# A change to a kernel

A Trainium2 kernel in raw Bass. Each change is traced through the code before it is run; then its result is given, and at the end why.

## The inputs

From the reference program:

~~~python
kernel_name = 'mk_prb_d2_jaxref_r8_5a176e'
~~~

The reference program's inputs, by name, type and shape:

~~~text
L0_attn_x: float32 [8, 256, 128]
L0_attn_norm_g: float32 [128]
L0_attn_norm_b: float32 [128]
L0_attn_f_Win: float32 [512, 128]
L0_attn_f_convw: float32 [256, 1, 4]
L0_attn_f_convb: float32 [256]
L0_attn_f_Wx: float32 [40, 256]
L0_attn_f_Wdt: float32 [256, 8]
L0_attn_f_bdt: float32 [256]
L0_attn_f_Alog: float32 [256, 16]
L0_attn_f_D: float32 [256]
L0_attn_f_Wout: float32 [128, 256]
L0_attn_b_Win: float32 [512, 128]
L0_attn_b_convw: float32 [256, 1, 4]
L0_attn_b_convb: float32 [256]
L0_attn_b_Wx: float32 [40, 256]
L0_attn_b_Wdt: float32 [256, 8]
L0_attn_b_bdt: float32 [256]
L0_attn_b_Alog: float32 [256, 16]
L0_attn_b_D: float32 [256]
L0_attn_b_Wout: float32 [128, 256]
L0_ffn_W1: float32 [8, 128, 512]
L0_ffn_b1: float32 [8, 512]
L0_ffn_W2: float32 [8, 512, 128]
L0_ffn_b2: float32 [8, 128]
L0_ffn_Wr: float32 [128, 8]
L0_ffn_br: float32 [8]
L0_ffn_gamma: float32 [128]
L0_ffn_beta: float32 [128]
L1_attn_norm1_w: float32 [128]
L1_attn_norm2_w: float32 [128]
L1_attn_g_wq: float32 [128, 128]
L1_attn_g_kv_down: float32 [128, 32]
L1_attn_g_k_up: float32 [32, 32]
L1_attn_g_v_up: float32 [32, 32]
L1_attn_g_wo: float32 [128, 128]
L1_attn_l_wq: float32 [128, 128]
L1_attn_l_wk: float32 [128, 32]
L1_attn_l_wv: float32 [128, 32]
L1_attn_l_wo: float32 [128, 128]
L1_ffn_Wg: float32 [128, 8]
L1_ffn_W1: float32 [8, 128, 512]
L1_ffn_W2: float32 [8, 512, 128]
~~~

## The kernel

This version passes the check below. Parts that the changes do not touch are left out, as marked.

~~~python
from contextlib import ExitStack
import concourse.bass as bass
from concourse import mybir
from concourse.bass import ds
F32 = mybir.dt.float32
BF16 = mybir.dt.bfloat16
F16 = mybir.dt.float16
U32 = mybir.dt.uint32
ALU = mybir.AluOpType
ACT = mybir.ActivationFunctionType
AX = mybir.AxisListType
P = 128
D = 128
SEQS, SEQ = 8, 256
TOK = SEQS * SEQ
TILES = TOK // P
INNER = 256
HALVES = INNER // P
STATES = 16
RANK = 8
TAPS = 4
LN_EPS = 1e-5
RMS_EPS = 1e-6
EXPERTS = 8
HIDDEN = 512
CHUNKS = HIDDEN // P
HEADS, KV, HD = 16, 4, 8
GROUP = HEADS // KV
LAT = 32
WINDOW = 32
VW = 32
CAP = SEQ // EXPERTS
COLS = 512
PAIRS = TOK // COLS
STEPS = 2 * PAIRS
ALL = STEPS * STATES
UNITS = 2 * HALVES
DEEP = 3
DRIVES = 3
B_RING = 4
AHEAD = 3
C_BANKS = 2
PAIRS0 = 2 * SEQS
GROUPS = 2 * SEQS // 2
GT = TILES // 4
QH, KH = GT * HEADS, GT * KV
RING = 4
NPAR = TAPS + 3 + STATES
XROWS = 3 * 2 * STATES + RANK
DT_ROW = 3 * 2 * STATES
PACK = HIDDEN + CHUNKS + HIDDEN
PACK1 = 2 * HIDDEN
MASKED = -30000.0
SIGNALS = [
    "x_loaded0", "x_loaded1", "x_loaded2", "x_loaded3", "consts_loaded", "mamba_weights_loaded", "gate_weights_loaded", "l1_weights_loaded",
    "expert_loaded0", "expert_loaded1", "expert_loaded2", "expert_loaded3", "out_stored",
    "halfconst",
    "spread_ready", "a_ready", "a_exp", "diag_ready", "zero_cols",
    "ln_sum", "ln_centred", "ln_squared", "ln_sum2", "ln_var", "ln_pow", "ln_done", "ln_turned", "ln_copied",
    "side_ready", "side_free",
    "u_copied", "conv_tap", "u_ready", "z_ready", "hi_ready", "mid_ready",
    "bc_part", "bc_ready", "dtr_ready", "dt_abs", "dt_exp", "dt_ln", "dt_ready", "dtu_ready",
    "b_spread", "b_copied", "c_spread", "decay_ready", "drive_ready", "scan_done", "hc_ready", "y_added",
    "gated", "acc_added",
    "pool_mean", "gate_step", "gate_act", "index_ready", "cw_ready",
    "bias_ready", "moe_bias", "e0_up", "e0_gelu", "e0_down", "e0_added", "ln0_step", "ln0_var", "ln0_pow", "ln0_added",
# ... lines 67 to 73 left out
def timeline():
    def events(words):
        names = [word.rstrip("0123456789") for word in words.split()]
        return [(name, *(int(c) for c in word[len(name):])) for name, word in zip(names, words.split())]
    order = events("A00 S00 A01 S01 B00 A02 S02 B01 C00 A03 S03 B02 C01 T00 B03 C02 T01 C03 T02 T03 "
                   "gate0 gate1 gate2 bias up0")
    readers = list(order)
    tensor = {5: "T10", 6: "u00 T11", 7: "u01 T12", 8: "z00 T13", 9: "z01", 11: "x0", 13: "dt00", 15: "dt01"}
    others = {0: "A10 A11", 1: "A12 A13", 2: "S10 S11", 3: "S12 S13 B10 B11", 4: "C10 C11 B12 B13", 5: "T10 C12 C13",
              6: "u00 T11", 7: "u01 T12", 8: "z00 T13", 9: "z01", 10: "setup", 11: "x0", 12: "mid0", 13: "dt00"}
    for p in range(PAIRS0):
        if p + 1 < PAIRS0:
            order.append(("up", p + 1))
        order += events(tensor.get(p, "")) + [("down", p)]
        readers.append(("hidden", p))
        if p == PAIRS0 - 1:
            readers += events("dt01 rates")
        readers += [("down", p)] + events(others.get(p, ""))
    start = len(order)
    for g in range(STEPS):
        slots = {}
        if g:
            slots[7] = ("finish", g - 1)
        if g + 1 < STEPS:
            slots.update({0: ("u", g + 1, 0), 2: ("u", g + 1, 1), 5: ("z", g + 1, 0), 6: ("z", g + 1, 1), 9: ("x", g + 1),
                          10: ("mid", g + 1), 11: ("dt", g + 1, 0), 13: ("dt", g + 1, 1)})
        for j in range(STATES):
            order.append(("spread", g * STATES + j))
            if j in slots:
                order.append(slots[j])
            order.append(("state", g * STATES + j))
    order += [("end",)] + [("finish", STEPS - 1)] + events("T20 T21 T22 T23")
    rest = [ev for ev in order[start:] if ev[0] != "spread"]
    k = 0
    while k + 1 < len(rest):
        if rest[k][0] != "state" and rest[k + 1][0] == "state":
            rest[k], rest[k + 1] = rest[k + 1], rest[k]
            k += 1
        k += 1
    last = rest.index(("end",))
    rest[last:] = events("A20 S20 A21 S21") + [("end",)] + events("A22 B20 C20 S22 B21 C21") + \
        [("finish", STEPS - 1)] + events("T20 A23 S23 T21 B22 C22 T22 B23 C23 T23")
    return order, readers + rest
ORDER, READERS = timeline()
STAGE = {kind: {ev: n for n, ev in enumerate(ev for ev in (ORDER if kind == "T" else READERS) if ev[0] == kind)}
         for kind in "ASBCT"}
SIDE = {ev: n for n, ev in enumerate(ev for ev in ORDER if ev[0] in ("gate", "u", "z", "x", "dt", "finish"))}
def attention_timeline():
    slots = {}
    def put(at, *ev):
        slots.setdefault(at, []).append(ev)
# ... lines 125 to 145 left out
BLOCKS = ((0, 0), (1, 1), (0, 1))
UNITS1 = 2 * SEQS * len(BLOCKS) * KV // 2
AT_ORDER, AT_READERS = attention_timeline()
FILL = AT_READERS[:AT_READERS.index(("unit", 0))]
assert set(FILL) == set(AT_ORDER[:len(FILL)])
AT_ORDER, AT_READERS = AT_ORDER[len(FILL):], AT_READERS[len(FILL):]
LATER = FILL[4:]
FILL_AT = {e: LATER[2 * (e - 1):2 * e if e < EXPERTS - 1 else None] for e in range(1, EXPERTS)}
TURN = {ev: n for n, ev in enumerate(ev for ev in FILL + AT_ORDER if ev[0] in ("turn", "back"))}
PREP = {ev: n for n, ev in enumerate(ev for ev in FILL + AT_ORDER if ev[0] in ("T", "L", "Q", "K", "O1", "O2"))}
def build(nc, a, out):
    with ExitStack() as ctx:
        def sb(name, shape, dt=F32):
            return ctx.enter_context(nc.sbuf_tensor(name, shape, dt))
        sem = {name: ctx.enter_context(nc.semaphore(name)) for name in SIGNALS}
        ps = ctx.enter_context(nc.psum_tensor("ps", [P, 8, 512], F32))
# ... lines 162 to 171 left out
        ident = sb("ident", [P, P])
        cols = sb("cols", [P, 4])
        par = sb("par", [P, 2, HALVES, NPAR])
        diagD = sb("diagD", [P, 2, HALVES, P])
# ... lines 176 to 179 left out
        def sb(name, shape, dt=F32):
            return l0.enter_context(nc.sbuf_tensor(name, shape, dt))
# ... lines 182 to 187 left out
        u_s = sb("u_s", [P, 2, HALVES, COLS])
        z_s = sb("z_s", [P, 2, HALVES, COLS])
        dt = sb("dt", [P, 2, HALVES, COLS])
        dtu = sb("dtu", [P, 2, HALVES, COLS])
        dt_a = sb("dt_a", [P, COLS])
        dt_b = sb("dt_b", [P, COLS])
        dtr = sb("dtr", [P, COLS])
        bc = sb("bc", [96, 2, COLS], BF16)
        bc_rest = sb("bc_rest", [96, COLS])
        bc_mid = sb("bc_mid", [96, COLS], BF16)
        b_sb = sb("b_sb", [P, B_RING, COLS])
        w_r = sb("w_r", [P, EXPERTS])
        br = sb("br", [SEQS, EXPERTS])
        b2 = sb("b2", [EXPERTS, D])
        gb = sb("gb", [P, 2, D])
        small = sb("small", [SEQS, 16, EXPERTS])
        iota8 = sb("iota8", [SEQS, EXPERTS])
        pooled = sb("pooled", [P, SEQS])
        index = sb("index", [SEQS, EXPERTS], U32)
        ones8 = sb("ones8", [SEQS, P])
        cwT = sb("cwT", [EXPERTS, SEQS])
        wdiag = sb("wdiag", [SEQS, SEQS, 2])
        cw = sb("cw", [P, 2 * SEQS])
        seqstat = sb("seqstat", [P, 2, 4, 2])
        e0 = ExitStack()
        wbuf = e0.enter_context(nc.sbuf_tensor("wbuf", [P, RING, PACK], F32))
        hT = e0.enter_context(nc.sbuf_tensor("hT", [P, 2, CHUNKS, SEQ], F32))
        e0.close()
        drive = sb("drive", [P, DRIVES * HALVES, COLS])
        decay = sb("decay", [P, DEEP * HALVES, COLS])
        h = sb("h", [P, UNITS, COLS])
        hc = sb("hc", [P, DEEP * HALVES, COLS])
        yg = sb("yg", [P, HALVES, COLS])
        l0.close()
        def sb(name, shape, dt=F32):
            return ctx.enter_context(nc.sbuf_tensor(name, shape, dt))
        rope = sb("rope", [P, 2, 2, 2 * D])
        rope_k = sb("rope_k", [P, 2, 2, GT * KV * HD])
        masks = sb("masks", [P, 3, P], F16)
        ident16 = sb("ident16", [P, P], F16)
        w_q = sb("w_q", [P, 2, D])
        w_kvd = sb("w_kvd", [P, LAT])
        w_kvu = sb("w_kvu", [LAT, 2 * KV * HD])
        w_kv = sb("w_kv", [P, 2 * KV * HD])
        w_o = sb("w_o", [P, 2, D])
        w_g = sb("w_g", [P, EXPERTS])
        tri = sb("tri", [P, 2, P], F16)
        iota32 = sb("iota32", [P, CAP])
# ... lines 236 to 241 left out
        ks = sb("ks", [P, 2, KH, 4, HD], F16)
        qT = sb("qT", [P, 2, GROUP, SEQ], F16)
        kT = sb("kT", [P, 2, SEQ], F16)
        v_ring = sb("v_ring", [P, 2, GT, KV, VW])
        avT = sb("avT", [P, 2, COLS])
        den = sb("den", [P, 2, HEADS])
        latT = sb("latT", [LAT, TOK])
        route = sb("route", [P, 6, TILES, EXPERTS])
        rstat = sb("rstat", [P, 4, TILES])
        mask16 = sb("mask16", [P, TILES, EXPERTS], F16)
        slot = sb("slot", [P, TILES, EXPERTS, CAP])
        slotT = sb("slotT", [P, 2, TILES, P])
        xe = sb("xe", [P, SEQS, EXPERTS, CAP])
        eo = slot[:].rearrange("p t e c -> p (t e c)")[:, 0:SEQS * 2 * D].rearrange("p (b s d) -> p b s d", b=SEQS, s=2)
        probs = sb("probs", [P, 3, KV, COLS])
        wbuf1 = sb("wbuf1", [P, RING, PACK1])
        hT1 = probs[:].rearrange("p n g c -> p (n g c)")[:, 0:2 * CHUNKS * SEQ].rearrange("p (r c n) -> p r c n", r=2, c=CHUNKS)
        heads = moe
        B_BANK, C_BANK, Y_BANK, SIDE_BANK = 0, 1, 3, 7
        PREP_BANK, TURN_BANK, AV_BANK = 6, 7, 4
        BACK_BANK = TURN_BANK
        side = ps[:, SIDE_BANK, :]
        block = ctx.enter_context(nc.Block())
        def after(eng, name, count):
            if not (isinstance(count, int) and count <= 0):
                eng.wait_ge(sem[name], count)
        def seqs(t):
            return t.rearrange("p (b t) -> p b t", t=SEQ)
        @block.sync
        def _(sp):
            for k in range(4):
                rows = slice(4 * k, 4 * k + 4)
                sp.dma_start(x_sb[:, rows], a["x"].rearrange("(t p) d -> p t d", p=P)[:, rows]) \
                    .then_inc(sem[f"x_loaded{k}"], 16)
            sp.dma_start(ident[:], a["ident"]).then_inc(sem["consts_loaded"], 16)
            sp.dma_start(cols[:], a["cols"]).then_inc(sem["consts_loaded"], 16)
            sp.dma_start(par[:], a["par"]).then_inc(sem["consts_loaded"], 16)
# ... lines 279 to 309 left out
        def _(pool):
# ... lines 311 to 313 left out
            def drive_state(N):
                for half in range(HALVES):
                    after(pool, "b_copied", N + 1)
                    after(pool, "scan_done", 2 * (N - DRIVES) + half + 1)
                    pool.tensor_tensor(drive[:, 2 * (N % DRIVES) + half], dtu[:, N // STATES % 2, half], b_sb[:, N % B_RING], ALU.mult) \
                        .then_inc(sem["drive_ready"], 1)
            for ev in READERS:
                if ev[0] == "B":
                    rows = slice(4 * ev[2], 4 * ev[2] + 4)
                    pool.wait_ge(sem["ln_var"], STAGE["B"][ev] + 1)
                    pool.tensor_tensor(stat[:, 3, rows], stat[:, 2, rows], halfc[:, rows], ALU.pow).then_inc(sem["ln_pow"], 1)
                elif ev[:2] == ("C", 2):
                    rows = slice(4 * ev[2], 4 * ev[2] + 4)
                    pool.wait_ge(sem["ln_pow"], STAGE["B"]["B", 2, ev[2]] + 1)
                    pool.wait_ge(sem["ln_centred"], STAGE["A"]["A", 2, ev[2]] + 1)
                    pool.tensor_tensor(xn[:, rows], xm[:, rows], stat[:, 3, rows].unsqueeze(2).broadcast_to([P, 4, D]), ALU.mult) \
                        .then_inc(sem["ln_done"], 1)
                elif ev[0] == "state":
                    N = ev[1]
                    if N == 0:
                        pool.wait_ge(sem["dtu_ready"], HALVES)
                        pool.wait_ge(sem["e0_down"], PAIRS0)
                        for first in range(DRIVES - 1):
                            drive_state(first)
                    M = N + DRIVES - 1
                    if M < ALL:
                        if M % STATES == 0:
                            pool.wait_ge(sem["dtu_ready"], HALVES * (M // STATES + 1))
                        drive_state(M)
                elif ev[0] == "dt":
# ... lines 344 to 350 left out
                elif ev[0] == "down" and ev[1] % 2:
                    b = ev[1] // 2
                    pool.wait_ge(sem["ln0_var"], b + 1)
                    pool.tensor_tensor(seqstat[:, b % 2, 3], seqstat[:, b % 2, 2], halfc[:, 0:2], ALU.pow) \
                        .then_inc(sem["ln0_pow"], 1)
            pool.wait_ge(sem["ln_done"], STAGE["C"]["C", 2, 3] + 1)
            pool.memset(v_ring[:], 0.0).then_inc(sem["ones_ready"], 1)
            pool.wait_ge(sem["ones_ready"], 1)
# ... lines 359 to 365 left out
        def _(act):
            act.preload_act_table_set("natural_log_exp_and_others")
            def norm_part(ev):
                kind, use, k = ev
                rows, toks = slice(4 * k, 4 * k + 4), slice(k * 512, (k + 1) * 512)
                if kind == "S":
                    act.wait_ge(sem["ln_centred"], STAGE["A"]["A", use, k] + 1)
                    act.activation(sq[:, rows], xm[:, rows], ACT.Square).then_inc(sem["ln_squared"], 1)
                elif kind == "T":
                    act.wait_ge(sem["ln_turned"], STAGE["T"][ev] + 1)
                    if use != 1:
                        act.activation(xnT[:, toks], ps[:, k], ACT.Copy).then_inc(sem["ln_copied"], 1)
                    else:
                        act.activation(xmT[:, toks], ps[:, 6], ACT.Identity,
                                       scale=cols[:, 0:1], bias=cols[:, 1:2]).then_inc(sem["ln_copied"], 1)
            def gelu(p):
                after(act, "e0_down", p - 1)
                for c in range(CHUNKS):
                    act.wait_ge(sem["e0_up"], 2 * p + c // 2 + 1)
                    act.activation(hT[:, p % 2, c], ps[:, 2 * (p % 2) + c // 2, (c % 2) * SEQ:(c % 2 + 1) * SEQ], ACT.Gelu,
                                   bias=wbuf[:, p % RING, HIDDEN + c:HIDDEN + c + 1]).then_inc(sem["e0_gelu"], 1)
            def side_part(ev):
                kind, g, half = (*ev, 0)[:3]
# ... lines 389 to 396 left out
                elif kind == "z" and half == 0:
                    after(act, "gated", HALVES * (g - 1))
                    act.activation(z_s[:, g % 2, 0], side, ACT.Copy).then_inc(sem["side_free"], 1)
                elif kind == "z":
                    act.activation(z_s[:, g % 2, 1], side, ACT.Silu).then_inc(sem["side_free"], 1)
                    act.wait_ge(sem["side_free"], SIDE["z", g, 0] + 1)
                    act.activation(z_s[:, g % 2, 0], z_s[:, g % 2, 0], ACT.Silu).then_inc(sem["z_ready"], 1)
                    act.wait_ge(sem["conv_tap"], 3 * HALVES * (g + 1))
                    act.activation(u_s[:, g % 2], conv[:], ACT.Silu).then_inc(sem["u_ready"], 1)
                    if g:
                        act.preload_act_table_set("natural_log_exp_and_others")
                elif kind == "x":
                    act.activation(dtr[DT_ROW:DT_ROW + RANK], ps[DT_ROW:DT_ROW + RANK, SIDE_BANK], ACT.Copy) \
                        .then_inc(sem["dtr_ready"], 1)
                    after(act, "c_spread", STATES * (g - 1))
                    act.activation(bc[:, g % 2], ps[0:96, SIDE_BANK], ACT.Copy).then_inc(sem["hi_ready"], 1)
                else:
                    n = HALVES * g + half
# ... lines 415 to 424 left out
            def mid(g):
                act.wait_ge(sem["side_free"], SIDE["x", g] + 1)
                after(act, "bc_ready", g)
                act.activation(bc_mid[:], bc_rest[:], ACT.Copy).then_inc(sem["mid_ready"], 1)
            def copy_b(N):
                after(act, "b_spread", N + 1)
                after(act, "drive_ready", 2 * (N - B_RING) + 2)
                act.activation(b_sb[:, N % B_RING], ps[:, B_BANK], ACT.Copy).then_inc(sem["b_copied"], 1)
            def state(N):
                g, j = N // STATES, N % STATES
                lo = 0 if g >= PAIRS else 1
                if j == 0:
                    act.wait_ge(sem["dt_ready"], HALVES * (g + 1))
                    act.wait_ge(sem["a_ready"], 1)
                if N == 0:
                    for first in range(AHEAD):
                        copy_b(first)
                for half in range(HALVES):
                    turned = N - PAIRS * STATES
                    if N == 0:
                        act.wait_ge(sem["zero_cols"], 1)
                    elif 0 <= turned < DEEP:
                        act.wait_ge(sem["zero_cols"], 2 + 2 * turned + half)
                    after(act, "scan_done", 2 * (N - DEEP) + half + 1)
                    act.activation(seqs(decay[:, 2 * (N % DEEP) + half])[:, :, lo:lo + SEQ - 1],
                                   seqs(dt[:, g % 2, half])[:, :, lo:lo + SEQ - 1],
                                   ACT.Exp, scale=negA[:, g // PAIRS, half, j:j + 1]).then_inc(sem["decay_ready"], 1)
                    if half == 0 and N + AHEAD < ALL:
                        copy_b(N + AHEAD)
            def gate():
                act.wait_ge(sem["gate_step"], 2)
                act.activation(small[:, 2], small[:, 1], ACT.Exp).then_inc(sem["gate_act"], 1)
                act.wait_ge(sem["gate_step"], 6)
                act.activation(small[:, 9, 0:1], small[:, 8, 0:1], ACT.Exp).then_inc(sem["gate_act"], 1)
            for ev in READERS:
                if ev[0] == "state":
                    state(ev[1])
                elif ev[0] in ("u", "z", "x", "dt"):
                    side_part(ev)
                elif ev[0] in "ASBCT":
                    norm_part(ev)
                elif ev[0] == "mid":
                    mid(ev[1])
# ... lines 468 to 474 left out
            def prepare(ev):
# ... lines 476 to 479 left out
                if kind == "rms":
                    if l:
                        act.wait_ge(sem["prep_free"], PREP["O2", k] + 1)
                    else:
                        act.wait_ge(sem["ln_done"], STAGE["C"]["C", 2, k] + 1)
                    act.activation(sq[:, rows], (acc if l else xn)[:, rows], ACT.Square).then_inc(sem["rms_sq"], 1)
                elif kind == "T":
# ... lines 487 to 509 left out
                elif kind == "split":
                    act.wait_ge(sem["qk_normed"], G + 1)
                    if G >= 2:
                        act.wait_ge(sem["turn_q"], TURN["turn", 2 * G - 3, 2] + 1)
                    act.activation(qs[:, r, :, 0:2], qk[:, r, 0:QH].unsqueeze(2).broadcast_to([P, QH, 2, HD]), ACT.Copy) \
                        .then_inc(sem["qk_hi"], 1)
# ... lines 516 to 545 left out
            def exps(U):
                t = U // 2
                heads_u = slice(2 * (U % 2), 2 * (U % 2) + 2)
                act.wait_ge(sem["scores_ready"], U + 1)
                after(act, "av_done", t - 2)
                if t >= 3 * SEQS and BLOCKS[t % 3] == (0, 1):
                    keys, width = slice(P - WINDOW, P), GROUP * WINDOW
                else:
                    keys, width = slice(0, P), COLS
                act.activation(probs[keys, t % 3, heads_u, 0:width], ps[keys, heads_u, 0:width], ACT.Exp,
                               scale=HD ** -0.5).then_inc(sem["probs_ready"], 1)
            def copy_av(n):
                act.wait_ge(sem["av_done"], 3 * (n // 2) + (3 if n % 2 else 1))
                if n >= 2:
                    act.wait_ge(sem["turn_q"], TURN["back", n - 2] + 1)
                act.activation(avT[:, n % 2], ps[:, AV_BANK + n % 2], ACT.Copy).then_inc(sem["av_copied"], 1)
            for ev in AT_READERS:
                if ev[0] == "unit":
                    exps(ev[1])
                elif ev[0] == "copy":
                    copy_av(ev[1])
                elif ev[0] not in ("turn", "back", "average"):
                    prepare(ev)
        @block.vector
        def _(dve):
            def setup():
                dve.wait_ge(sem["consts_loaded"], 48)
                dve.tensor_tensor(spreadf[:], ident[0:96, 0:32], ident[0:96, 32:64], ALU.add).then_inc(sem["spread_ready"], 1)
                dve.wait_ge(sem["spread_ready"], 1)
                dve.tensor_tensor(spread_w[:], spreadf[:], ident[0:96, 64:96], ALU.add).then_inc(sem["spread_ready"], 1)
                for dr in range(2):
                    for half in range(HALVES):
                        dve.tensor_scalar(diagD[:, dr, half], ident[:], par[:, dr, half, TAPS + 2:TAPS + 3], None,
                                          ALU.mult).then_inc(sem["diag_ready"], 1)
            def rates():
                dve.wait_ge(sem["a_exp"], 1)
                dve.tensor_scalar(negA[:], negA[:], -1.0, None, ALU.mult).then_inc(sem["a_ready"], 1)
                dve.wait_ge(sem["e0_down"], PAIRS0)
                zero_boundary(slice(0, DEEP * HALVES), 0)
            def norm_part(ev):
                kind, use, k = ev
                n = STAGE[kind][ev]
                rows = slice(4 * k, 4 * k + 4)
                src, dst = ((x_sb, xn), (xn, xm), (x_sb, xn))[use]
                def over(t):
                    return t.unsqueeze(2).broadcast_to([P, 4, D])
                if kind == "A":
                    if use == 0:
                        dve.wait_ge(sem[f"x_loaded{k}"], 16)
                    elif use == 1:
                        dve.wait_ge(sem["ln_done"], STAGE["C"]["C", 0, k] + 1)
                    else:
                        dve.wait_ge(sem["side_free"], SIDE["finish", PAIRS + k] + 1)
                    dve.tensor_reduce(stat[:, 0, rows], src[:, rows], AX.X, ALU.add).then_inc(sem["ln_sum"], 1)
                    dve.wait_ge(sem["ln_sum"], 2 * n + 1)
                    dve.tensor_scalar(stat[:, 1, rows], stat[:, 0, rows], 1.0 / D, None, ALU.mult).then_inc(sem["ln_sum"], 1)
                    dve.wait_ge(sem["ln_sum"], 2 * n + 2)
                    dve.tensor_tensor(xm[:, rows], src[:, rows], over(stat[:, 1, rows]), ALU.subtract) \
                        .then_inc(sem["ln_centred"], 1)
                elif kind == "B":
                    dve.wait_ge(sem["ln_squared"], STAGE["S"]["S", use, k] + 1)
                    dve.tensor_reduce(stat[:, 0, rows], sq[:, rows], AX.X, ALU.add).then_inc(sem["ln_sum2"], 1)
                    dve.wait_ge(sem["ln_sum2"], n + 1)
                    dve.tensor_scalar(stat[:, 2, rows], stat[:, 0, rows], 1.0 / D, LN_EPS, ALU.mult, ALU.add) \
                        .then_inc(sem["ln_var"], 1)
                elif kind == "C" and use < 2:
                    dve.wait_ge(sem["ln_pow"], STAGE["B"]["B", use, k] + 1)
                    dve.wait_ge(sem["ln_centred"], STAGE["A"]["A", use, k] + 1)
                    dve.tensor_tensor(dst[:, rows], xm[:, rows], over(stat[:, 3, rows]), ALU.mult).then_inc(sem["ln_done"], 1)
                elif kind == "T" and use == 0:
                    dve.wait_ge(sem["ln_copied"], STAGE["T"][ev] + 1)
                    dve.tensor_reduce(pooled[:, 2 * k:2 * k + 2], seqs(xnT[:, k * 512:(k + 1) * 512]), AX.X, ALU.add) \
                        .then_inc(sem["pool_mean"], 1)
            def side_part(ev):
                kind, g, half = (*ev, 0)[:3]
                dr = g // PAIRS
                if kind == "u":
# ... lines 623 to 625 left out
                    for k in range(1, TAPS):
                        if dr == 0:
                            to, of = slice(k, SEQ), slice(0, SEQ - k)
                        else:
                            to, of = slice(0, SEQ - k), slice(k, SEQ)
                        c = seqs(conv[:, half])[:, :, to]
                        after(dve, "conv_tap", 3 * n + k - 1)
                        dve.scalar_tensor_tensor(out=c, in0=seqs(u_raw[:, half])[:, :, of],
                                                 scalar=par[:, dr, half, TAPS - 1 - k:TAPS - k], in1=c,
                                                 op0=ALU.mult, op1=ALU.add).then_inc(sem["conv_tap"], 1)
                elif kind == "x":
                    dve.wait_ge(sem["hi_ready"], g + 1)
                    dve.tensor_tensor(bc_rest[:], ps[0:96, SIDE_BANK], bc[:, g % 2], ALU.subtract) \
                        .then_inc(sem["side_free"], 1)
                elif kind == "mid":
                    dve.wait_ge(sem["mid_ready"], g + 1)
                    dve.tensor_copy(bc[32:64, g % 2], bc_mid[32:64]).then_inc(sem["bc_part"], 1)
                    dve.tensor_tensor(bc[64:96, g % 2], bc_rest[64:96], bc_mid[64:96], ALU.subtract) \
                        .then_inc(sem["bc_ready"], 1)
                elif kind == "dt":
                    dve.wait_ge(sem["dt_ln"], HALVES * g + half + 1)
                    after(dve, "decay_ready", STATES * HALVES * (g - 1))
                    dve.tensor_tensor(dt[:, g % 2, half], dt_a[:], dt_b[:], ALU.add).then_inc(sem["dt_ready"], 1)
            def scan(N, half):
                q = 2 * N + half
                k = 2 * (N % 2) + half
                dve.wait_ge(sem["decay_ready"], q + 1)
                dve.wait_ge(sem["drive_ready"], q + 1)
                after(dve, "hc_ready", q - UNITS + 1)
                turn = slice(None, None, -1) if N // STATES >= PAIRS else slice(None)
                dve.tensor_tensor_scan(h[:, k, turn], decay[:, 2 * (N % DEEP) + half, turn], drive[:, 2 * (N % DRIVES) + half, turn], 0.0,
                                       ALU.mult, ALU.add).then_inc(sem["scan_done"], 1)
            def times_c(N, half):
                q = 2 * N + half
                k = 2 * (N % 2) + half
                dve.wait_ge(sem["scan_done"], q + 1)
                dve.wait_ge(sem["c_spread"], N + 1)
                after(dve, "y_added", q - DEEP * HALVES + 1)
                dve.tensor_tensor(hc[:, 2 * (N % DEEP) + half], h[:, k], ps[:, C_BANK + N % C_BANKS], ALU.mult).then_inc(sem["hc_ready"], 1)
            def zero_boundary(slots, col):
                dve.memset(decay[:, slots].rearrange("p k (b t) -> p k b t", t=SEQ)[:, :, :, col:col + 1], 0.0) \
                    .then_inc(sem["zero_cols"], 1)
            def state(N):
                if N == 0:
                    dve.wait_ge(sem["zero_cols"], 1)
                last = PAIRS * STATES - DEEP <= N < PAIRS * STATES
                scan(N, 0)
                if N:
                    times_c(N - 1, 1)
                if N > STATES and N % STATES == 4:
                    gate_y(N // STATES - 1)
                scan(N, 1)
                for half in range(HALVES):
                    if last:
                        dve.wait_ge(sem["scan_done"], 2 * N + half + 1)
                        zero_boundary(slice(2 * (N % DEEP) + half, 2 * (N % DEEP) + half + 1), SEQ - 1)
                times_c(N, 0)
            def gate_y(g):
                for half in range(HALVES):
                    dve.wait_ge(sem["y_added"], STATES * HALVES * (g + 1) - 1 + half)
                    if g:
                        dve.wait_ge(sem["side_ready"], SIDE["finish", g - 1] + 1)
                    dve.tensor_tensor(yg[:, half], ps[:, Y_BANK + 2 * (g % 2) + half], z_s[:, g % 2, half], ALU.mult) \
                        .then_inc(sem["gated"], 1)
            def finish(ev):
                g = ev[1]
                rows = slice(4 * (g % PAIRS), 4 * (g % PAIRS) + 4)
                dve.wait_ge(sem["side_ready"], SIDE[ev] + 1)
                if g >= PAIRS:
                    dve.wait_ge(sem["side_free"], SIDE["finish", g - PAIRS] + 1)
                else:
                    dve.wait_ge(sem["ln0_added"], SEQS)
                dve.tensor_tensor((x_sb if g >= PAIRS else acc)[:, rows], acc[:, rows],
                                  side.rearrange("p (t d) -> p t d", d=D), ALU.add).then_inc(sem["side_free"], 1)
            def gate():
                step = [0]
                def link(ins):
                    step[0] += 1
                    ins.then_inc(sem["gate_step"], 1)
                    dve.wait_ge(sem["gate_step"], step[0])
                s = small
                dve.wait_ge(sem["gate_weights_loaded"], 96)
                dve.wait_ge(sem["side_ready"], SIDE["gate", 0] + 1)
                dve.scalar_tensor_tensor(out=s[:, 0], in0=side[0:SEQS, 0:EXPERTS], scalar=1.0 / SEQ, in1=br[:],
                                         op0=ALU.mult, op1=ALU.add).then_inc(sem["side_free"], 1)
                dve.wait_ge(sem["side_free"], SIDE["gate", 0] + 1)
# ... lines 712 to 734 left out
            def gate_copy(k):
                dve.wait_ge(sem["side_ready"], SIDE["gate", k] + 1)
                if k == 1:
                    dve.tensor_copy(cwT[:], side[0:EXPERTS, 0:SEQS]).then_inc(sem["side_free"], 1)
                else:
                    dve.tensor_copy(cw[:], side[:, 0:2 * SEQS]).then_inc(sem["side_free"], 1)
# ... lines 741 to 753 left out
            def pair(p):
# ... lines 755 to 758 left out
                q = dt[:, 1, r, 0:SEQ].rearrange("p (t d) -> p t d", d=D)
                dve.wait_ge(sem["e0_down"], p + 1)
                after(dve, "e0_added", p)
                dve.scalar_tensor_tensor(out=m if k else rows, in0=ps[:, 4 + k, 0:2 * D].rearrange("p (t d) -> p t d", d=D),
                                         scalar=cw[:, p:p + 1], in1=rows, op0=ALU.mult, op1=ALU.add) \
                    .then_inc(sem["e0_added"], 1)
                if k == 0:
                    return
                st = seqstat[:, r]
                def over(t):
                    return t.unsqueeze(2).broadcast_to([P, 2, D])
                def link(k, ins):
                    ins.then_inc(sem["ln0_step"], 1)
                    dve.wait_ge(sem["ln0_step"], 8 * b + k)
                dve.wait_ge(sem["e0_added"], p + 1)
                link(1, dve.tensor_reduce(st[:, 0], m, AX.X, ALU.add))
                link(2, dve.tensor_scalar(st[:, 1], st[:, 0], 1.0 / D, None, ALU.mult))
# ... lines 776 to 875 left out
            def link(ins):
                step[0] += 1
                ins.then_inc(sem["r_dve"], 1)
                dve.wait_ge(sem["r_dve"], step[0])
            def per_expert(t):
                return t.unsqueeze(2).broadcast_to([P, TILES, EXPERTS])
# ... lines 882 to 908 left out
            def copy_turned(b, part):
                dve.wait_ge(sem["turn_q"], TURN["turn", b, part] + 1)
                if part == 0:
                    after(dve, "scores_ready", 6 * (b - 1))
                    ins = dve.tensor_copy(kT[:, b % 2], ps[:, TURN_BANK, 0:SEQ])
                else:
                    ins = dve.tensor_copy(qT[:, b % 2, :, (part - 1) * P:part * P],
                                          ps[:, TURN_BANK].rearrange("p (j n) -> p j n", n=P))
                ins.then_inc(sem["turn_copied"], 1)
            def fill(e):
                for ev in FILL_AT.get(e, ()):
                    if ev[0] == "turn":
                        copy_turned(ev[1], ev[2])
                    else:
                        prepare(ev)
            for e in range(EXPERTS):
                dve.wait_ge(sem["e_down"], e + 1)
                dve.tensor_copy(xe[:, :, e], ps[:, 4 + e % 2, 0:SEQ].rearrange("p (b c) -> p b c", c=CAP)).then_inc(sem["e_out"], 1)
                fill(e + 1)
            for k in range(4):
# ... lines 929 to 935 left out
            def head_out(n):
                o = ps[:, BACK_BANK].rearrange("p (j g d) -> p g j d", j=GROUP, g=KV)
                dve.wait_ge(sem["turn_q"], TURN["back", n] + 1)
                if n >= 2:
                    dve.wait_ge(sem["turn_copied"], TURN["back", n - 2] + 1)
                dve.reciprocal(den[:, n % 2].rearrange("p (g j) -> p g j", g=KV), o[:, :, :, HD]) \
                    .then_inc(sem["den_done"], 1)
                dve.wait_ge(sem["den_done"], n + 1)
                dve.tensor_tensor(heads[:, n % TILES].rearrange("p (g j d) -> p g j d", g=KV, j=GROUP),
                                  o[:, :, :, 0:HD],
                                  den[:, n % 2].rearrange("p (g j) -> p g j", g=KV).unsqueeze(3)
                                  .broadcast_to([P, KV, GROUP, HD]), ALU.mult).then_inc(sem["turn_copied"], 1)
# ... lines 948 to 955 left out
        def _(pe):
            def side_free(ev):
                after(pe, "side_free", SIDE[ev])
            pe.wait_ge(sem["consts_loaded"], 48)
            def norm_part(ev):
                _, use, k = ev
                pe.wait_ge(sem["ln_done"], STAGE["C"]["C", use, k] + 1)
                if use == 2:
                    pe.wait_ge(sem["b_copied"], ALL)
                    pe.wait_ge(sem["hc_ready"], HALVES * ALL)
                    pe.wait_ge(sem["gated"], HALVES * (STEPS - 1))
                if use == 1 and k:
                    pe.wait_ge(sem["ln_copied"], STAGE["T"]["T", 1, k - 1] + 1)
                bank = 6 if use == 1 else k
                for t in range(4):
                    last = pe.transpose(ps[:, bank, t * P:(t + 1) * P], (xm if use == 1 else xn)[:, 4 * k + t], ident[:])
                last.then_inc(sem["ln_turned"], 1)
                if use == 2 and k:
                    logits(k - 1)
            def logits(k):
                pe.wait_ge(sem["l1_weights_loaded"], 13 * 16)
                pe.wait_ge(sem["ln_copied"], STAGE["T"]["T", 2, k] + 1)
                for t in range(4 * k, 4 * k + 4):
                    last = pe.matmul(ps[:, 4, t * EXPERTS:(t + 1) * EXPERTS], xnT[:, t * P:(t + 1) * P], w_g[:],
                                     start=True, stop=True)
                return last
            def project(ev):
                kind, g, half = (*ev, 0)[:3]
                dr = g // PAIRS
                toks = slice((g % PAIRS) * COLS, (g % PAIRS + 1) * COLS)
                side_free(ev)
                if kind in "uz":
                    c = (kind == "z") * INNER + half * P
                    pe.wait_ge(sem["mamba_weights_loaded"], 64)
                    pe.wait_ge(sem["ln_copied"], STAGE["T"]["T", 1, g % PAIRS] + 1)
                    last = pe.matmul(side, w_in[:, dr, c:c + P], xmT[:, toks], start=True, stop=True)
                elif kind == "x":
                    pe.wait_ge(sem["u_ready"], g + 1)
                    for h2 in range(HALVES):
                        last = pe.matmul(ps[0:XROWS, SIDE_BANK], w_x[:, dr, h2], u_s[:, g % 2, h2],
                                         start=(h2 == 0), stop=(h2 == HALVES - 1))
                else:
                    pe.wait_ge(sem["dtr_ready"], g + 1)
                    last = pe.matmul(side, w_dt[DT_ROW:DT_ROW + RANK, dr, half * P:(half + 1) * P],
                                     dtr[DT_ROW:DT_ROW + RANK], start=True, stop=True)
                last.then_inc(sem["side_ready"], 1)
            def add_y(N):
                g = N // STATES
                if N % STATES == 0:
                    if N == 0:
                        pe.wait_ge(sem["e0_added"], PAIRS0)
                    after(pe, "gated", HALVES * (g - 1))
                    for half in range(HALVES):
                        pe.matmul(ps[:, Y_BANK + 2 * (g % 2) + half], diagD[:, g // PAIRS, half], u_s[:, g % 2, half],
                                  start=True, stop=True, skip_group_check=True)
                for half in range(HALVES):
                    pe.wait_ge(sem["hc_ready"], 2 * N + half + 1)
                    pe.matmul(ps[:, Y_BANK + 2 * (g % 2) + half], ident[:], hc[:, 2 * (N % DEEP) + half], start=False, stop=True,
                              skip_group_check=True).then_inc(sem["y_added"], 1)
            def spread_b(N):
                g, j = N // STATES, N % STATES
                if j == 0:
                    pe.wait_ge(sem["bc_ready"], g + 1)
                after(pe, "b_copied", N)
                pe.matmul(ps[:, B_BANK], spread_w[:, j:j + 1].broadcast_to([96, P]), bc[:, g % 2],
                          start=True, stop=True).then_inc(sem["b_spread"], 1)
            def spread(N):
                g, j = N // STATES, N % STATES
                if N == 0:
                    pe.wait_ge(sem["spread_ready"], 2)
                    pe.wait_ge(sem["diag_ready"], 4)
                    pe.wait_ge(sem["e0_gelu"], CHUNKS * PAIRS0)
                    for first in range(AHEAD):
                        spread_b(first)
                if N + AHEAD < ALL:
                    spread_b(N + AHEAD)
                after(pe, "hc_ready", 2 * (N - C_BANKS) + 2)
                pe.matmul(ps[:, C_BANK + N % C_BANKS], spread_w[:, STATES + j:STATES + j + 1].broadcast_to([96, P]),
                          bc[:, g % 2], start=True, stop=True).then_inc(sem["c_spread"], 1)
            def finish(ev):
                g = ev[1]
                side_free(ev)
                pe.wait_ge(sem["gated"], HALVES * (g + 1))
                for t in range(4):
                    for half in range(HALVES):
                        last = pe.matmul(side[:, t * D:(t + 1) * D], yg[:, half, t * P:(t + 1) * P],
                                         w_out[:, g // PAIRS, half], start=(half == 0), stop=(half == HALVES - 1))
                last.then_inc(sem["side_ready"], 1)
# ... lines 1044 to 1057 left out
            def up(p):
                r, k = p % RING, p % 2
                x = xnT[:, p // 2 * SEQ:(p // 2 + 1) * SEQ]
                pe.wait_ge(sem[f"expert_loaded{r}"], 16 * (p // RING + 1))
                after(pe, "e0_gelu", CHUNKS * (p - 1))
                for c in range(CHUNKS):
                    last = pe.matmul(ps[:, 2 * k + c // 2, (c % 2) * SEQ:(c % 2 + 1) * SEQ],
                                     wbuf[:, r, c * P:(c + 1) * P], x, start=True, stop=True)
                    if c % 2:
                        last.then_inc(sem["e0_up"], 1)
            def down(p):
                r, k = p % RING, p % 2
                bank = ps[:, 4 + k]
                after(pe, "e0_added", p - 1)
                if p == 0:
                    pe.wait_ge(sem["moe_bias"], 2)
                for t in range(2):
                    for c in range(CHUNKS):
                        if t == 0:
                            pe.wait_ge(sem["e0_gelu"], CHUNKS * p + c + 1)
                        last = pe.matmul(bank[:, t * D:(t + 1) * D], hT[:, k, c, t * P:(t + 1) * P],
                                         wbuf[:, r, HIDDEN + CHUNKS + c * D:HIDDEN + CHUNKS + (c + 1) * D],
                                         start=(c == 0), stop=(c == CHUNKS - 1))
                last.then_inc(sem["e0_down"], 1)
            def bias():
                pe.wait_ge(sem["side_free"], SIDE["gate", 2] + 1)
                for b in range(SEQS):
                    last = pe.matmul(ps[:, 4 + b // 4, (b % 4) * D:(b % 4 + 1) * D], cwT[:, b:b + 1].broadcast_to([EXPERTS, P]),
                                     b2[:], start=True, stop=True)
                last.then_inc(sem["bias_ready"], 1)
            for ev in ORDER:
                if ev[0] == "spread":
                    spread(ev[1])
                elif ev[0] == "state":
                    if ev[1] >= DEEP:
                        add_y(ev[1] - DEEP)
                elif ev[0] in ("u", "z", "x", "dt"):
                    project(ev)
                elif ev[0] == "finish":
                    finish(ev)
                elif ev[0] == "end":
                    for N in range(ALL - DEEP, ALL):
                        add_y(N)
                elif ev[0] == "T":
                    norm_part(ev)
                elif ev[0] == "gate":
                    gate(ev)
                elif ev[0] == "bias":
                    bias()
                elif ev[0] == "up":
                    up(ev[1])
                elif ev[0] == "down":
                    down(ev[1])
            def prepare(ev):
                kind, G = ev
                l, k = G // 4, G % 4
                bank = ps[:, PREP_BANK]
                after(pe, "prep_free", PREP[ev])
                if kind == "T":
                    pe.wait_ge(sem["rms_done"], G + 1)
                elif kind == "O1":
                    pe.wait_ge(sem["turn_copied"], TURN["back", GT * (G + 1) - 1] + 1)
                if kind == "L":
                    last = pe.matmul(ps[0:LAT, PREP_BANK], w_kvd[:], xmT[:, k * GT * P:(k + 1) * GT * P], start=True, stop=True)
                else:
                    for t in range(GT):
                        tile = slice((GT * k + t) * P, (GT * k + t + 1) * P)
                        if kind in ("T", "O1"):
                            last = pe.transpose(bank[:, t * P:(t + 1) * P], (xm if kind == "T" else heads)[:, GT * k + t], ident[:])
# ... lines 1127 to 1139 left out
            pe.matmul(ps[:, 5, 64:128], tri[:, 1], mask16[:, 0::2], start=True, stop=False)
            pe.matmul(ps[:, 5, 64:128], tri[:, 0], mask16[:, 1::2], start=False, stop=True).then_inc(sem["r_pe"], 1)
            prepare(("Q", 0))
            pe.wait_ge(sem["r_dve"], 13)
# ... lines 1144 to 1149 left out
            for k in range(8):
# ... lines 1151 to 1157 left out
                last.then_inc(sem["d_turn"], 1)
            def turn(b, part):
                G, r = b // 2, b // 2 % 2
                first = 2 * (b % 2)
# ... lines 1162 to 1175 left out
            def up(e):
                pe.wait_ge(sem[f"expert_loaded{e % RING}"], 16 * (PAIRS0 // RING + e // RING + 1))
                after(pe, "e_gelu", CHUNKS * (e - 1))
                for c in range(CHUNKS):
                    last = pe.matmul(ps[:, 2 * (e % 2) + c // 2, (c % 2) * SEQ:(c % 2 + 1) * SEQ],
                                     wbuf1[:, e % RING, c * P:(c + 1) * P], xe[:, :, e],
                                     start=True, stop=True)
                    if c % 2:
                        last.then_inc(sem["e_up"], 1)
            def down(e):
                pe.wait_ge(sem["e_gelu"], CHUNKS * (e + 1))
                after(pe, "e_out", e - 1)
                for c in range(CHUNKS):
                    last = pe.matmul(ps[:, 4 + e % 2, 0:SEQ], wbuf1[:, e % RING, HIDDEN + c * D:HIDDEN + (c + 1) * D],
                                     hT1[:, e % 2, c], start=(c == 0), stop=(c == CHUNKS - 1))
                last.then_inc(sem["e_down"], 1)
# ... lines 1192 to 1216 left out
            def scores(U):
# ... lines 1218 to 1222 left out
                if t % 3 < 2:
                    pe.wait_ge(sem["turn_copied"], TURN["turn", b, 1 + t % 3] + 1)
                after(pe, "probs_ready", U - 1)
                near = slice(P - WINDOW, P)
# ... lines 1227 to 1260 left out
            def turn_back(n):
                pe.wait_ge(sem["av_copied"], n + 1)
                after(pe, "turn_copied", TURN["back", n])
                for j in range(GROUP):
                    last = pe.transpose(ps[:, BACK_BANK, j * P:(j + 1) * P], avT[:, n % 2, j * P:(j + 1) * P], ident[:])
                last.then_inc(sem["turn_q"], 1)
# ... lines 1267 to 1279 left out
    def mamba(p):
        w = {k: np.asarray(v[f"L0_attn_{p}_{k}"]) for k in ("Win", "convw", "convb", "Wx", "Wdt", "bdt", "Alog", "D", "Wout")}
        per = np.concatenate([w["convw"][:, 0], w["convb"][:, None], w["bdt"][:, None], w["D"][:, None], w["Alog"]], 1)
        bc = w["Wx"][RANK:].T
        return {
            "par": per.reshape(HALVES, P, NPAR).transpose(1, 0, 2),
            "w_in": w["Win"].T,
            "w_x": np.concatenate([bc, bc, bc, w["Wx"][:RANK].T], 1).reshape(HALVES, P, XROWS).transpose(1, 0, 2),
            "w_dt": w["Wdt"].T,
            "w_out": w["Wout"].T.reshape(HALVES, P, D).transpose(1, 0, 2),
        }
# ... lines 1291 to 1313 left out
def constants():
# ... lines 1315 to 1319 left out
    for base in (1000000.0, 10000.0):
# ... lines 1321 to 1324 left out
        ropes.append([np.tile(t, (1, HEADS)).reshape(2, P, D).transpose(1, 0, 2).reshape(P, 2 * D) for t in (cos, sin)])
# ... lines 1326 to 1337 left out
def kernel(**inputs):
# ... lines 1339 to 1344 left out
    for name, a in layouts(inputs).items():
        a = _np.ascontiguousarray(a)
        arrays[f"in_{name}"] = a
        args[name] = nc.dram_tensor(f"in_{name}", a.shape, _mybir.dt.from_np(a.dtype), kind="ExternalInput").ap()
    out = nc.dram_tensor("out", (TOK, D), F32, kind="ExternalOutput").ap()
# ... lines 1350 to 1353 left out
~~~

## The check

Each version is built for the chip and then run in the instruction-level simulator with its race detector on. The run must end, and the outputs must be finite and agree with the reference within bounds. A version can fail by a data race, a semaphore race, a deadlock, NaN or inf, wrong values, a read of memory that it has not written, or a refusal by the build. The simulator fills memory that was never written with NaN and refuses most reads of bytes that still belong to an earlier tile.

## Change 1, to the kernel above

~~~diff
--- before.py
+++ after.py
@@ -35,7 +35,8 @@
 STEPS = 2 * PAIRS
 ALL = STEPS * STATES
 UNITS = 2 * HALVES
-DEEP = 3
+DEEP = 4
+LAG = 2
 DRIVES = 3
 B_RING = 4
 AHEAD = 3
@@ -214,7 +215,6 @@
         hT = e0.enter_context(nc.sbuf_tensor("hT", [P, 2, CHUNKS, SEQ], F32))
         e0.close()
         drive = sb("drive", [P, DRIVES * HALVES, COLS])
-        decay = sb("decay", [P, DEEP * HALVES, COLS])
         h = sb("h", [P, UNITS, COLS])
         hc = sb("hc", [P, DEEP * HALVES, COLS])
         yg = sb("yg", [P, HALVES, COLS])
@@ -257,7 +257,8 @@
         wbuf1 = sb("wbuf1", [P, RING, PACK1])
         hT1 = probs[:].rearrange("p n g c -> p (n g c)")[:, 0:2 * CHUNKS * SEQ].rearrange("p (r c n) -> p r c n", r=2, c=CHUNKS)
         heads = moe
-        B_BANK, C_BANK, Y_BANK, SIDE_BANK = 0, 1, 3, 7
+        B_BANK, C_BANK, Y_BANK, SIDE_BANK = 0, 1, 4, 7
+        DECAY_BANKS = (3, 6)
         PREP_BANK, TURN_BANK, AV_BANK = 6, 7, 4
         BACK_BANK = TURN_BANK
         side = ps[:, SIDE_BANK, :]
@@ -440,13 +441,12 @@
                     for first in range(AHEAD):
                         copy_b(first)
                 for half in range(HALVES):
-                    turned = N - PAIRS * STATES
                     if N == 0:
-                        act.wait_ge(sem["zero_cols"], 1)
-                    elif 0 <= turned < DEEP:
-                        act.wait_ge(sem["zero_cols"], 2 + 2 * turned + half)
-                    after(act, "scan_done", 2 * (N - DEEP) + half + 1)
-                    act.activation(seqs(decay[:, 2 * (N % DEEP) + half])[:, :, lo:lo + SEQ - 1],
+                        act.wait_ge(sem["zero_cols"], 1 + half)
+                    elif N == PAIRS * STATES:
+                        act.wait_ge(sem["zero_cols"], HALVES + 1 + half)
+                    after(act, "scan_done", 2 * (N - 1) + half + 1)
+                    act.activation(seqs(ps[:, DECAY_BANKS[half]])[:, :, lo:lo + SEQ - 1],
                                    seqs(dt[:, g % 2, half])[:, :, lo:lo + SEQ - 1],
                                    ACT.Exp, scale=negA[:, g // PAIRS, half, j:j + 1]).then_inc(sem["decay_ready"], 1)
                     if half == 0 and N + AHEAD < ALL:
@@ -580,8 +580,10 @@
             def rates():
                 dve.wait_ge(sem["a_exp"], 1)
                 dve.tensor_scalar(negA[:], negA[:], -1.0, None, ALU.mult).then_inc(sem["a_ready"], 1)
-                dve.wait_ge(sem["e0_down"], PAIRS0)
-                zero_boundary(slice(0, DEEP * HALVES), 0)
+                dve.wait_ge(sem["e0_gelu"], CHUNKS * PAIRS0)
+                dve.wait_ge(sem["ln_copied"], STAGE["T"]["T", 1, PAIRS - 1] + 1)
+                for half in range(HALVES):
+                    zero_boundary(half, 0)
             def norm_part(ev):
                 kind, use, k = ev
                 n = STAGE[kind][ev]
@@ -653,7 +655,7 @@
                 dve.wait_ge(sem["drive_ready"], q + 1)
                 after(dve, "hc_ready", q - UNITS + 1)
                 turn = slice(None, None, -1) if N // STATES >= PAIRS else slice(None)
-                dve.tensor_tensor_scan(h[:, k, turn], decay[:, 2 * (N % DEEP) + half, turn], drive[:, 2 * (N % DRIVES) + half, turn], 0.0,
+                dve.tensor_tensor_scan(h[:, k, turn], ps[:, DECAY_BANKS[half], turn], drive[:, 2 * (N % DRIVES) + half, turn], 0.0,
                                        ALU.mult, ALU.add).then_inc(sem["scan_done"], 1)
             def times_c(N, half):
                 q = 2 * N + half
@@ -662,30 +664,30 @@
                 dve.wait_ge(sem["c_spread"], N + 1)
                 after(dve, "y_added", q - DEEP * HALVES + 1)
                 dve.tensor_tensor(hc[:, 2 * (N % DEEP) + half], h[:, k], ps[:, C_BANK + N % C_BANKS], ALU.mult).then_inc(sem["hc_ready"], 1)
-            def zero_boundary(slots, col):
-                dve.memset(decay[:, slots].rearrange("p k (b t) -> p k b t", t=SEQ)[:, :, :, col:col + 1], 0.0) \
+            def zero_boundary(half, col):
+                dve.memset(seqs(ps[:, DECAY_BANKS[half]])[:, :, col:col + 1], 0.0) \
                     .then_inc(sem["zero_cols"], 1)
             def state(N):
                 if N == 0:
-                    dve.wait_ge(sem["zero_cols"], 1)
-                last = PAIRS * STATES - DEEP <= N < PAIRS * STATES
+                    dve.wait_ge(sem["zero_cols"], HALVES)
+                last = N == PAIRS * STATES - 1
                 scan(N, 0)
                 if N:
                     times_c(N - 1, 1)
-                if N > STATES and N % STATES == 4:
+                if N > STATES and N % STATES == LAG:
                     gate_y(N // STATES - 1)
                 scan(N, 1)
                 for half in range(HALVES):
                     if last:
                         dve.wait_ge(sem["scan_done"], 2 * N + half + 1)
-                        zero_boundary(slice(2 * (N % DEEP) + half, 2 * (N % DEEP) + half + 1), SEQ - 1)
+                        zero_boundary(half, SEQ - 1)
                 times_c(N, 0)
             def gate_y(g):
                 for half in range(HALVES):
                     dve.wait_ge(sem["y_added"], STATES * HALVES * (g + 1) - 1 + half)
                     if g:
                         dve.wait_ge(sem["side_ready"], SIDE["finish", g - 1] + 1)
-                    dve.tensor_tensor(yg[:, half], ps[:, Y_BANK + 2 * (g % 2) + half], z_s[:, g % 2, half], ALU.mult) \
+                    dve.tensor_tensor(yg[:, half], ps[:, Y_BANK + half], z_s[:, g % 2, half], ALU.mult) \
                         .then_inc(sem["gated"], 1)
             def finish(ev):
                 g = ev[1]
@@ -1004,13 +1006,13 @@
                 if N % STATES == 0:
                     if N == 0:
                         pe.wait_ge(sem["e0_added"], PAIRS0)
-                    after(pe, "gated", HALVES * (g - 1))
+                    after(pe, "gated", HALVES * g)
                     for half in range(HALVES):
-                        pe.matmul(ps[:, Y_BANK + 2 * (g % 2) + half], diagD[:, g // PAIRS, half], u_s[:, g % 2, half],
+                        pe.matmul(ps[:, Y_BANK + half], diagD[:, g // PAIRS, half], u_s[:, g % 2, half],
                                   start=True, stop=True, skip_group_check=True)
                 for half in range(HALVES):
                     pe.wait_ge(sem["hc_ready"], 2 * N + half + 1)
-                    pe.matmul(ps[:, Y_BANK + 2 * (g % 2) + half], ident[:], hc[:, 2 * (N % DEEP) + half], start=False, stop=True,
+                    pe.matmul(ps[:, Y_BANK + half], ident[:], hc[:, 2 * (N % DEEP) + half], start=False, stop=True,
                               skip_group_check=True).then_inc(sem["y_added"], 1)
             def spread_b(N):
                 g, j = N // STATES, N % STATES
@@ -1089,14 +1091,14 @@
                 if ev[0] == "spread":
                     spread(ev[1])
                 elif ev[0] == "state":
-                    if ev[1] >= DEEP:
-                        add_y(ev[1] - DEEP)
+                    if ev[1] >= LAG:
+                        add_y(ev[1] - LAG)
                 elif ev[0] in ("u", "z", "x", "dt"):
                     project(ev)
                 elif ev[0] == "finish":
                     finish(ev)
                 elif ev[0] == "end":
-                    for N in range(ALL - DEEP, ALL):
+                    for N in range(ALL - LAG, ALL):
                         add_y(N)
                 elif ev[0] == "T":
                     norm_part(ev)
~~~

### Trace

1. Hunks in order.
 - Constants: `DEEP` 3→4, new `LAG = 2`.
 - SBUF tile `decay` (3·2·2 KiB = 12 KiB) goes. `hc` grows from 6 to 8 slots (+4 KiB).
 - `Y_BANK` 3→4, new `DECAY_BANKS = (3, 6)`.
 - ACT `state`: writes decay to PSUM, with new `zero_cols` and `scan_done` counts.
 - `rates`: waits `e0_gelu` and `ln_copied` instead of `e0_down`, and issues two memsets.
 - `scan`: reads PSUM. `zero_boundary(half, col)` works per bank.
 - DVE `state`: `last` is one N, and `gate_y` runs at j = 2.
 - `gate_y` and `add_y`: Y banks 4 and 5 for every g, with `gated` at `HALVES * g`.
 - PE loop: lag 2 instead of DEEP.

2. Numbers: PAIRS = 4, STEPS = 8, STATES = 16, ALL = 128. Scan-phase banks: B 0, C 1 and 2, decay 3 and 6, Y 4 and 5, side 7. All eight are used and none is shared.

3. Is the PSUM operand legal? The scan takes `ps[:, DECAY_BANKS[half], turn]` and `drive`, so one input is in PSUM and one in SBUF. The Trainium skill's PSUM page allows VectorE at most one PSUM tensor input. `drive` and `h` are SBUF. The ACT output is fp32 `[P, 2, 255]` and the memset is fp32 `[P, 2, 1]`; both are 4-byte writes. The reversed slice keeps its step inside the partition. Legal.

4. Are banks 3 and 6 free at the first memset? Bank 3 was last written by `up(15)` (k = 1, c = 2, 3) and read by `gelu(15)`. `dve.wait_ge(sem["e0_gelu"], CHUNKS * PAIRS0)` is 64, reached only by the last gelu of p = 15. Bank 6 was written by the use-1 transposes, and `STAGE["T"]["T", 1, PAIRS - 1] + 1` on `ln_copied` covers ACT's read of T13. Gate results go to `side`; bias and down use 4 and 5. The ordering `hidden 15, dt01, rates, down 15` leaves gelu(15) needing `e0_down` 14 only, so DVE does not block itself.

5. `zero_cols` counts. The two initial memsets give 1 and 2. ACT at N = 0 waits 1 for half 0 and 2 for half 1; DVE waits 2 before its first scan. At N = 63 DVE waits `scan_done` 127, then zeroes column 255 of bank 3 (count 3), then 128 and bank 6 (count 4). ACT at N = 64 waits 3 and 4. Forward writes columns 1..255 and backward 0..254, so the zero columns survive every intermediate N and the whole bank is written before each scan.

6. With a single decay slot per half, can ACT overwrite early? For N it waits `2 * (N - 1) + half + 1`: N = 1, half 0 waits 1; N = 127, half 1 waits 254. Each is the completion of the scan that read that bank. `scan` waits `decay_ready` q + 1. ACT may write bank 6 while DVE reads bank 3, which are different banks. No conflict.

7. Does that create a cycle? ACT's half 0 of N needs scan(N−1, 0), which DVE issued in state N−1. Between halves, `copy_b(N + AHEAD)` needs `b_spread` N + 4, from PE `spread(N)`, and `drive_ready` 2N, from Pool's earlier event. `spread(N)` needs `hc_ready` 2N − 2, which is `times_c(N−2, 1)` in DVE state N−1. Every edge points backwards.

8. The Y banks are now single-buffered. Take g = 1. PE at state event 18 runs `add_y(16)` and waits `gated` 2. DVE state(18) runs `scan(18, 0)`, `times_c(17, 1)`, then `gate_y(0)`, waiting `y_added` 31 and 32. Those come from `add_y(15)` at PE event 17, whose `hc_ready` 32 is `times_c(15, 1)` in DVE state 16. `times_c(17, 1)` needs `c_spread` 18 from `spread(17)`, earlier on PE. The wait closes. For g = 7, PE event 114 waits `gated` 14; `gate_y(6)` waits `y_added` 223 and 224 from `add_y(111)` at event 113, and `finish(5)` side_ready was issued at step 6, slot 7. Same shape.

9. Could PE stall before event 18 on the `u` projection at slot 2? It precedes `add_y(16)` and needs `side_free` from the reader placed after ACT/DVE state 16. Parts of `side_part` are left out; the relative order of side events is unchanged, and nothing printed makes those readers need `add_y(16)`.

10. Y read against write: half 0 is read after `y_added` 32g − 1 while PE may still write bank 5 only. The next write of bank 4 is the `start=True` diagonal matmul after `gated` 2g. For g = 0 it is `e0_added` 16, which covers the down results in 4 and 5. The start flag clears its own bank, and each half has its own bank, so accumulation stays intact.

11. The `hc` ring has 8 slots: `times_c` waits `y_added` q − 7. At N = 18, half 0 that is 29, `add_y(14)` half 0, done at event 16. The `h` ring is unchanged: q = 36 waits `hc_ready` 33, so scan(18, 0) needs times_c(16, 0).

12. End. PE runs `add_y(126)` and `add_y(127)` at `end`, together with the earlier lags giving all 128. DVE's own `end` lines are left out. `finish(7)` waits `gated` 16 and precedes T20 in ORDER, so `logits` on bank 4 follows the last Y read. T23 on bank 3 follows `hc_ready` 256, hence scan(127). `PREP_BANK` 6 is used later still.

13. SBUF overlay. Against the expert tiles (wbuf and hT, about 24.4 KiB) now lie drive, `h` and the start of `hc`. Pool waits `e0_down` 16 before drive; `scan` waits `drive_ready`; `times_c` waits `scan_done`. The removed `e0_down` wait on DVE protected only the SBUF `decay`. The layer-0 block ends 8 KiB lower, and tiles ahead of `drive` keep their places. The weight DMA waits of the next layer are left out; the moved tail tiles only come lower, and compute writes there follow `ln_done` of the last stage.

14. `z_s`: ACT z(g, 0) waits `gated` 2(g−1), now satisfied earlier. `yg` is still guarded by `side_ready` of finish(g−1).

15. Weighing. The riskiest new access is the single Y pair reused each step, closed by `after(pe, "gated", HALVES * g)` with `gate_y` moved to j = 2 and `LAG` 2 so that it is reachable. The memset into PSUM is closed by the `e0_gelu` and `ln_copied` waits. No fault was found; the residue is the left-out `end` handling. The forecast is a pass.

Verdict before the run: it passes the check (chance of passing: 85 in 100).

### Result

The version passed the check. It also gave the right result on a Trainium2 chip.

## Why change 1 passed

A near version deadlocked:

~~~text
DeadlockException: Deadlock detected!
simulate(): machine quiescent with 17 timeline(s) still parked — deadlock:
  Core 0: DVE waits for an instruction of its own.
  Core 0: DVE is stuck at I-3723 (EventSemaphore, just before kernel.py:666): e0_added (Sem164) is 15 and must be >= 16. DVE I-3727 (TensorScalarPtr, kernel.py:762) would add 1, but comes 3 instructions after this wait, on the same engine.
  Core 0: PE is stuck at I-7075 (Matmult, kernel.py:1020): b_copied (Sem145) is 3 and must be >= 4. ACT I-1479 (Activation, kernel.py:432) would add 1, but comes 1
~~~

From that version to this one (the hunks that bear on the fault; 4 others are left out):

~~~diff
--- before.py
+++ after.py
@@ -258,5 +258,6 @@
         hT1 = probs[:].rearrange("p n g c -> p (n g c)")[:, 0:2 * CHUNKS * SEQ].rearrange("p (r c n) -> p r c n", r=2, c=CHUNKS)
         heads = moe
-        B_BANK, C_BANK, Y_BANK, DECAY_BANK, SIDE_BANK = 0, 1, 3, 5, 7
+        B_BANK, C_BANK, Y_BANK, SIDE_BANK = 0, 1, 4, 7
+        DECAY_BANKS = (3, 6)
         PREP_BANK, TURN_BANK, AV_BANK = 6, 7, 4
         BACK_BANK = TURN_BANK
@@ -580,7 +581,8 @@
                 dve.wait_ge(sem["a_exp"], 1)
                 dve.tensor_scalar(negA[:], negA[:], -1.0, None, ALU.mult).then_inc(sem["a_ready"], 1)
-                dve.wait_ge(sem["e0_added"], PAIRS0)
+                dve.wait_ge(sem["e0_gelu"], CHUNKS * PAIRS0)
                 dve.wait_ge(sem["ln_copied"], STAGE["T"]["T", 1, PAIRS - 1] + 1)
-                zero_boundary(slice(0, HALVES), 0)
+                for half in range(HALVES):
+                    zero_boundary(half, 0)
             def norm_part(ev):
                 kind, use, k = ev
~~~

The riskiest place is the first zeroing of the decay columns, because `rates` runs on DVE before the last expert pair is added. The printed timeline appends `dt01 rates` to READERS ahead of `("down", 15)`.

The near version put decay in banks 5 and 6 and waited `dve.wait_ge(sem["e0_added"], PAIRS0)` in `rates`. `down` writes `ps[:, 4 + k]`, so bank 5 is not free until pair 15 has read it. That sixteenth `e0_added` comes from DVE's own `scalar_tensor_tensor` later in the stream. The message says so: 15 against 16, with I-3727 three instructions behind the wait on the same engine. PE's stop on `b_copied` 3 is likely downstream: ACT issues the fourth `copy_b` after a decay Exp that waits for `zero_cols`.

This version uses `DECAY_BANKS = (3, 6)`. Bank 3's last earlier user is `up(15)`, read by `gelu(15)`. So `dve.wait_ge(sem["e0_gelu"], CHUNKS * PAIRS0)`, 64, is enough, and `gelu(15)` needs only `e0_down` 14. Bank 6 is covered by the `ln_copied` wait for T13. Banks 4 and 5 go to Y, where PE, not DVE, waits `e0_added` 16. The rule, that an in-order queue cannot wait for its own later instruction, comes from the message and the code.

The trace in hindsight. The forecast was right. Step 4 decided it: it takes the event order `hidden 15, dt01, rates, down 15` and shows that `e0_gelu` 64 needs no later DVE work, which is the point the near version broke. The closing step ranked the single Y pair as riskier; steps 8 and 10 close that with counts that hold.

Step 13 is false in "about 24.4 KiB": `wbuf` is 16,448 bytes and `hT` 8,192, together 24,640 bytes, or 24.06 KiB. The conclusion is unaffected.

Steps 9, 12 and 13 leaned on left-out lines (`side_part`, DVE's `end`, the weight DMA waits), and step 4 on the unprinted DVE/ACT dispatch. The simulator pass settles those for the simulator; the separate chip run gave the right result.

To carry over. When a buffer moves into PSUM banks that an earlier phase used, find each bank's last reader and check that the wait for it is not on an increment that the waiting engine itself makes later in its own stream.
